# A change to a kernel

A Trainium2 kernel in raw Bass. Each change is traced through the code before it is run; then its result is given, and at the end why.

## The reference

~~~python
import numpy as np
import jax
import jax.numpy as jnp
def _softmax(x, axis=-1):
    return jax.nn.softmax(x, axis=axis)
def _gelu(x):
    return jax.nn.gelu(x, approximate=True)
def _silu(x):
    return jax.nn.silu(x)
def _sigmoid(x):
    return jax.nn.sigmoid(x)
def _layernorm(x, axis=-1, eps=1e-05):
    m = jnp.mean(x, axis=axis, keepdims=True)
    v = jnp.var(x, axis=axis, keepdims=True)
    return (x - m) / jnp.sqrt(v + eps)
def _scatter_add(tgt, idx, src, axis=0):
    return tgt.at[idx].add(src)
def _segment_sum(src, seg, n):
    return jax.ops.segment_sum(src, seg, n)
kernel_name = 'mk_rec_standalone_d1_rec_r8_7edb0b'
def setup_inputs(seed: int=0):
    np.random.seed(seed)
    _w = jnp.asarray
    def _rec_inputs():
        import jax
        import jax.numpy as jnp
        _rk = jax.random.key(seed)
        r_x = -0.000520686 + 1.00062 * jax.random.normal(jax.random.fold_in(_rk, 1), (512, 2, 1024), jnp.float32)
        return r_x
    r_x = _rec_inputs()
    def _L0_rec_setup():
        import jax, jax.numpy as jnp
        import numpy as np
        B, L, D, F = (1024, 2, 1024, 4096)
        key = jax.random.key(seed)
        k1, k2, k3 = jax.random.split(key, 3)
        scale = 1.0 / np.sqrt(D)
        x = jax.random.normal(k1, (B, L, D), dtype=jnp.float32)
        W_enc = jax.random.normal(k2, (L, D, F), dtype=jnp.float32) * scale
        b_enc = jnp.zeros((F,), dtype=jnp.float32)
        W_dec = jax.random.normal(k3, (L, F, D), dtype=jnp.float32) * scale
        b_dec = jnp.zeros((L, D), dtype=jnp.float32)
        return {'x': x, 'W_enc': W_enc, 'b_enc': b_enc, 'W_dec': W_dec, 'b_dec': b_dec}
    _L0_rec_all = _L0_rec_setup()
    _L0_rec_in = {k: v for k, v in _L0_rec_all.items() if k in ('W_enc', 'b_enc', 'W_dec', 'b_dec')}
    del _L0_rec_all
    return {'r_x': r_x, 'L0_rec_W_enc': _L0_rec_in['W_enc'], 'L0_rec_b_enc': _L0_rec_in['b_enc'], 'L0_rec_W_dec': _L0_rec_in['W_dec'], 'L0_rec_b_dec': _L0_rec_in['b_dec']}
def reference(r_x, L0_rec_W_enc, L0_rec_b_enc, L0_rec_W_dec, L0_rec_b_dec):
    import jax
    import jax.numpy as jnp
    def _L0_rec_ref(x, W_enc, b_enc, W_dec, b_dec):
        import jax, jax.numpy as jnp
        import numpy as np
        B, L, D, F = (1024, 2, 1024, 4096)
        f = jax.nn.relu(jnp.einsum('bld,ldf->bf', x, W_enc) + b_enc)
        x_hat = jnp.einsum('bf,lfd->bld', f, W_dec) + b_dec
        return x_hat
    y = _L0_rec_ref(r_x, L0_rec_W_enc, L0_rec_b_enc, L0_rec_W_dec, L0_rec_b_dec)
    return y
_drawn_inputs = setup_inputs
def setup_inputs(seed=0):
    import zlib
    import numpy as np
    out = dict(_drawn_inputs(seed))
    spreads = {'L0_rec_b_enc': (0.0, 0.1), 'L0_rec_b_dec': (0.0, 0.1)}
    factors = {}
    for name, (base, spread) in spreads.items():
        noise = np.random.default_rng([zlib.crc32(name.encode()), seed]).standard_normal(out[name].shape)
        drawn = base * np.exp(spread * noise) if base else spread * noise
        out[name] = jnp.asarray(drawn.astype(out[name].dtype))
    for name, factor in factors.items():
        out[name] = (out[name] * factor).astype(out[name].dtype)
    return out
~~~

## The kernel

This version passes the check below.

~~~python
from contextlib import ExitStack
import concourse.bass as bass
from concourse import mybir
def autoencoder_kernel(nc, xT, w_enc, b_enc, w_dec, b_dec, outT):
    F32 = mybir.dt.float32
    F32R = mybir.dt.float32r
    ACT = mybir.ActivationFunctionType
    ALU = mybir.AluOpType
    P = 128
    K, B = xT.shape
    LAYERS, F, D = w_dec.shape
    HB = B // 2
    C = 512
    PAIRS = 8
    RAW = 4
    WARM = 8
    assert LAYERS == 2 and K == 2 * PAIRS * P and B == 512 and D == 2 * C and F == 8 * C
    RUNS = [("enc1", True, 4, 0), ("enc2", False, 4, 0), ("dec1", False, 2, 0),
            ("dec2", True, 2, 0), ("dec3", True, 2, PAIRS), ("dec4", False, 2, PAIRS)]
    CHUNKS = [(r, kind, four, c, base) for r, (kind, four, n, base) in enumerate(RUNS) for c in range(n)]
    STEPS = len(CHUNKS) * PAIRS
    RUN_FIRST = [PAIRS * next(n for n, ch in enumerate(CHUNKS) if ch[0] == r) for r in range(len(RUNS))]
    RUN_LAST = [PAIRS * max(n for n, ch in enumerate(CHUNKS) if ch[0] == r) for r in range(len(RUNS))]
    FOUR = [CHUNKS[s // PAIRS][2] for s in range(STEPS)]
    BLOCKS = []
    for s in range(STEPS):
        before = BLOCKS[-1][1] if s else 0
        BLOCKS.append((before + 2, before + (4 if FOUR[s] else 3)))
    COPIES = {"enc1": 3, "enc2": 0, "dec1": 3, "dec2": 2, "dec3": 2, "dec4": 0}
    SUMS = {"enc1": 3, "enc2": 4, "dec1": 0, "dec2": 7, "dec3": 7, "dec4": 4}
    COPIED = [sum(COPIES[ch[1]] for ch in CHUNKS[:n]) for n in range(len(CHUNKS) + 1)]
    SUMMED = [sum(SUMS[ch[1]] for ch in CHUNKS[:n]) for n in range(len(CHUNKS) + 1)]
    FREES = {"enc1": [(True, 1), (True, 2), (True, 3), (False, 1)],
             "enc2": [(False, 2), (False, 3), (False, 4)],
             "dec4": [(False, 2), (False, 3), (False, 4)],
             "dec1": [(True, 1), (True, 2), (True, 3)],
             "dec2": [(True, 1), (True, 2), (False, 1), (False, 3)],
             "dec3": [(True, 1), (True, 2), (False, 1), (False, 3)]}
    def dve_sums_of(s):
        return 3 if FOUR[s] else 1
    W_SUMS = [0]
    for s in range(STEPS):
        W_SUMS.append(W_SUMS[-1] + dve_sums_of(s))
    TILE_STEP = [1, 2, 3, 4, 5, 5, 6, 6]
    TILED = [n for n, ch in enumerate(CHUNKS)
             if n and (CHUNKS[n - 1][1] == "enc2" or CHUNKS[n - 1][1] == "dec4")]
    def form_step(r, i):
        return i - 1 if r == 0 else RUN_LAST[r - 1] + i + 2
    FORMS_AT = {}
    for r in range(len(RUNS)):
        for i in range(PAIRS):
            FORMS_AT.setdefault(form_step(r, i), []).append((r, i))
    w_enc = w_enc.rearrange("l d (h f) -> (l d) h f", h=2)
    w_dec = w_dec.rearrange("l f d -> f l d")
    x_pairs = xT.rearrange("(h i p) b -> p i h b", h=2, p=P)
    with ExitStack() as ctx:
        def sbuf(name, shape, dt=F32):
            return ctx.enter_context(nc.sbuf_tensor(name, shape, dt))
        def sem(name):
            return ctx.enter_context(nc.semaphore(name))
        place = sbuf("place", [P, 76, HB])
        forms = sbuf("forms", [P, PAIRS, 2, 4, HB], F32R)
        w_raw = sbuf("w_raw", [P, RAW, 4 * C])
        w_split = sbuf("w_split", [P, 2, 2, 2, 2 * C], F32R)
        s_sum = sbuf("s_sum", [P, 2, HB])
        ident = sbuf("ident", [P, P])
        zeros = sbuf("zeros", [P, C], mybir.dt.bfloat16)
        b_enc_sb = sbuf("b_enc_sb", [P, F // P])
        b_dec_sb = sbuf("b_dec_sb", [P, LAYERS * D // P])
        sums = ctx.enter_context(nc.psum_tensor("sums", [P, 8, C], F32))
        w_loaded = [sem(f"w_loaded{s}") for s in range(RAW)]
        x_loaded = [sem(f"x_loaded{i}") for i in range(PAIRS + 1)]
        bias_loaded = sem("bias_loaded")
        zeros_set = sem("zeros_set")
        ident_set = sem("ident_set")
        w_sums_done = sem("w_sums_done")
        hi_done = sem("hi_done")
        lo_done = sem("lo_done")
        form_begun = sem("form_begun")
        form_summed = sem("form_summed")
        form_hi = sem("form_hi")
        form_lo = sem("form_lo")
        multiplied = sem("multiplied")
        copied = sem("copied")
        summed = sem("summed")
        transposed = sem("transposed")
        tile_out = sem("tile_out")
        tail_out = [sem("tail_out_act"), sem("tail_out_dve")]
        stored = sem("stored")
        T_PLACE = 72
        X_PLACE = [56, 60, 64, 68, 0, 4, T_PLACE, 48]
        X_AGAIN = 0
        def pair_place(r, i):
            if r < 2:
                return (X_AGAIN if r == 1 and i == PAIRS - 1 else X_PLACE[i]), 2
            q = i + RUNS[r][3]
            return (q // 4) * 16 + (q % 4) * 2, 8
        def whole(block):
            return place[:, block:block + 4, :].rearrange("p (m h) b -> p m (h b)", m=2)
        def out_place(n):
            _, kind, _, c, _ = CHUNKS[n]
            if kind in ("enc1", "enc2"):
                a, b = 8 * (1 + 2 * c), 8 * (2 + 2 * c)
                return a, b, a + 4, b + 4
            if c == 0:
                return 64, (T_PLACE if kind == "dec1" else 16), 20, 68
            return 0, 8, 12, 4
        U2, U3 = 24, 28
        OUT_PLACE = 32
        TAIL_BANK = [6, 7, 0, 1, 2, 3, 4, 5]
        def w_pos(s, p, n=1):
            return w_raw[:, s % RAW, p * C:(p + n) * C]
        def split(s, q, part):
            n = 2 if q == 0 or FOUR[s] else 1
            return w_split[:, s % 2, q, part, 0:n * C]
        def banks(p):
            return sums[:, 2 * p:2 * p + 2, :]
        def form_counts(r, i):
            return r * PAIRS + i + 1
        block = ctx.enter_context(nc.Block())
        @block.sync
        def _(sp):
            def load_w(s):
                _, kind, four, c, base = CHUNKS[s // PAIRS]
                i = s % PAIRS + base
                cols = slice(c * C, (c + 1) * C)
                w, half = (w_enc, PAIRS) if kind in ("enc1", "enc2") else (w_dec, 2 * PAIRS)
                if s >= RAW:
                    sp.wait_ge(lo_done, 2 * (s - RAW + 1))
                top, low = i * P, (half + i) * P
                if four:
                    sp.dma_start(w_pos(s, 0, 2).rearrange("p (h f) -> p h f", h=2),
                                 w[top:top + P, :, cols]).then_inc(w_loaded[s % RAW], 16)
                    sp.dma_start(w_pos(s, 2, 2).rearrange("p (h f) -> p h f", h=2),
                                 w[low:low + P, :, cols]).then_inc(w_loaded[s % RAW], 16)
                else:
                    sp.dma_start(w_pos(s, 0), w[top:top + P, 1, cols]).then_inc(w_loaded[s % RAW], 16)
                    sp.dma_start(w_pos(s, 1, 2).rearrange("p (h f) -> p h f", h=2),
                                 w[low:low + P, :, cols]).then_inc(w_loaded[s % RAW], 16)
            def load_x(i, block, loaded):
                sp.dma_start(whole(block), x_pairs[:, i, :, :]).then_inc(loaded, 16)
            def store(e):
                for t in range(8):
                    if e == 0:
                        sp.wait_ge(tile_out, 32 + t + 1)
                    else:
                        sp.wait_ge(tail_out[t % 2], t // 2 + 1)
                    row = (t // 4) * D + e * C + (t % 4) * P
                    src = OUT_PLACE + e * 16 + 2 * t
                    sp.dma_start(outT[row:row + P, :], place[:, src:src + 2, :]).then_inc(stored, 16)
            for s in range(RAW):
                load_x(s, X_PLACE[s], x_loaded[s])
                load_w(s)
            sp.dma_start(b_enc_sb[:], b_enc).then_inc(bias_loaded, 16)
            sp.dma_start(b_dec_sb[:], b_dec).then_inc(bias_loaded, 16)
            for s in range(RAW, PAIRS):
                load_x(s, X_PLACE[s], x_loaded[s])
                load_w(s)
            again = form_step(1, 4) + RAW
            for s in range(PAIRS, STEPS):
                load_w(s)
                if s == again:
                    sp.wait_ge(form_lo, form_counts(1, 4))
                    load_x(PAIRS - 1, X_AGAIN, x_loaded[PAIRS])
            store(0)
            store(1)
            sp.wait_ge(stored, 16 * 16)
        @block.gpsimd
        def _(pool):
            nc.gpsimd.memset(ident[:], 0.0).then_inc(ident_set, 1)
            pool.wait_ge(ident_set, 1)
            nc.gpsimd.affine_select(out=ident[:], in_=ident[:], compare_op=ALU.not_equal, fill=1.0,
                                    base=0, pattern=[[-1, P]], channel_multiplier=1).then_inc(ident_set, 1)
        @block.scalar
        def _(act):
            def hi(s, q):
                act.wait_ge(w_loaded[s % RAW], 32 * (s // RAW + 1))
                act.wait_ge(w_sums_done, W_SUMS[s + 1])
                if s >= 2:
                    act.wait_ge(multiplied, BLOCKS[s - 2][q])
                n = 2 if q == 0 or FOUR[s] else 1
                nc.scalar.copy(split(s, q, 0), w_pos(s, 2 * q, n)).then_inc(hi_done, 1)
            def form_his(r, i):
                at, kh = pair_place(r, i)
                if r < 2:
                    act.wait_ge(x_loaded[PAIRS if r == 1 and i == PAIRS - 1 else i], 16)
                else:
                    act.wait_ge(tile_out, 16 if r < 4 else 32)
                if r > 0:
                    act.wait_ge(multiplied, BLOCKS[RUN_LAST[r - 1] + i][1])
                if RUNS[r][1]:
                    nc.scalar.copy(forms[:, i, 0, 0:3:2, :],
                                   place[:, at:at + kh + 2:kh + 1, :]).then_inc(form_hi, 1)
                    act.wait_ge(form_summed, form_counts(r, i))
                    nc.scalar.copy(forms[:, i, 0, 1:4:2, :], s_sum[:]).then_inc(form_hi, 1)
                else:
                    nc.scalar.copy(forms[:, i, 0, 1, :], place[:, at + kh, :]).then_inc(form_hi, 1)
                    act.wait_ge(form_summed, form_counts(r, i))
                    nc.scalar.copy(forms[:, i, 0, 0:3:2, :], s_sum[:]).then_inc(form_hi, 1)
            def copy_out(n, k):
                kind = CHUNKS[n][1]
                y11, y12, y21, y22 = out_place(n)
                if kind == "enc1":
                    dst, p = [(y11, 0), (y12, 1), (y21, 2)][k]
                    if n >= 2:
                        act.wait_ge(form_lo, form_counts(0, 7) if n == 2 else form_counts(1, 3))
                elif kind == "dec1":
                    dst, p = [(y22, 0), (y11, 1), (y12, 2)][k]
                    if n == 8:
                        act.wait_ge(transposed, 32)
                    else:
                        act.wait_ge(form_lo, form_counts(3, 3))
                else:
                    dst, p = [(U2, 0), (U3, 1)][k]
                    act.wait_ge(form_lo, form_counts(3, PAIRS - 1))
                    act.wait_ge(summed, SUMMED[n])
                act.wait_ge(multiplied, BLOCKS[n * PAIRS + PAIRS - 1][0] - 2 + p + 1)
                nc.scalar.copy(whole(dst), banks(p)).then_inc(copied, 1)
            def tile(t):
                c, j = t // 8, t % 8
                act.wait_ge(transposed, t + 1)
                src = sums[:, 6 + t % 2, :]
                if c < 4:
                    if t == 0:
                        act.wait_ge(bias_loaded, 32)
                        act.wait_ge(form_lo, form_counts(1, PAIRS - 1))
                    at = 16 * c + 2 * j
                    col = (j // 4) * (F // P // 2) + c * 4 + j % 4
                    nc.scalar.activation(place[:, at:at + 2, :], src, ACT.Relu,
                                         bias=b_enc_sb[:, col:col + 1]).then_inc(tile_out, 1)
                else:
                    if t == 32:
                        act.wait_ge(form_lo, form_counts(5, PAIRS - 1))
                    at = OUT_PLACE + 2 * j
                    col = (j // 4) * (D // P) + j % 4
                    nc.scalar.activation(place[:, at:at + 2, :], src, ACT.Identity,
                                         bias=b_dec_sb[:, col:col + 1]).then_inc(tile_out, 1)
            form_his(0, 0)
            for s in range(STEPS):
                n, k = s // PAIRS, s % PAIRS
                hi(s, 0)
                if n and k == 1 and COPIES[CHUNKS[n - 1][1]] > 2:
                    copy_out(n - 1, 2)
                hi(s, 1)
                if n and k == 0 and COPIES[CHUNKS[n - 1][1]] > 1:
                    copy_out(n - 1, 0)
                    copy_out(n - 1, 1)
                for r, i in FORMS_AT.get(s, ()):
                    form_his(r, i)
                for m in TILED:
                    for j in range(8):
                        if s == m * PAIRS + TILE_STEP[j] + 2:
                            tile(TILED.index(m) * 8 + j)
            for j in range(8):
                if TILE_STEP[j] + 2 >= PAIRS:
                    tile(32 + j)
            for j in range(0, 8, 2):
                act.wait_ge(transposed, 40 + j + 1)
                at = OUT_PLACE + 16 + 2 * j
                col = (j // 4) * (D // P) + 4 + j % 4
                nc.scalar.activation(place[:, at:at + 2, :], sums[:, TAIL_BANK[j], :], ACT.Identity,
                                     bias=b_dec_sb[:, col:col + 1]).then_inc(tail_out[0], 1)
        @block.vector
        def _(dve):
            def add(out, a, b, op=ALU.add):
                return nc.vector.tensor_tensor(out, a, b, op)
            def w_sums(s):
                first = W_SUMS[s]
                dve.wait_ge(w_loaded[s % RAW], 32 * (s // RAW + 1))
                dst, src = (1, 0) if FOUR[s] else (0, 2)
                add(w_pos(s, dst), w_pos(s, dst), w_pos(s, src)).then_inc(w_sums_done, 1)
                if not FOUR[s]:
                    return
                dve.wait_ge(w_sums_done, first + 1)
                add(w_pos(s, 3), w_pos(s, 3), w_pos(s, 1)).then_inc(w_sums_done, 1)
                dve.wait_ge(w_sums_done, first + 2)
                add(w_pos(s, 2), w_pos(s, 2), w_pos(s, 3)).then_inc(w_sums_done, 1)
            def lo(s, q):
                dve.wait_ge(hi_done, 2 * s + q + 1)
                n = 2 if q == 0 or FOUR[s] else 1
                add(split(s, q, 1), w_pos(s, 2 * q, n), split(s, q, 0).bitcast(F32),
                    ALU.subtract).then_inc(lo_done, 1)
            def form_sums(r, i):
                at, kh = pair_place(r, i)
                if r < 2:
                    dve.wait_ge(x_loaded[PAIRS if r == 1 and i == PAIRS - 1 else i], 16)
                else:
                    dve.wait_ge(tile_out, 16 if r < 4 else 32)
                if r or i:
                    dve.wait_ge(form_lo, form_counts(r, i) - 1)
                if RUNS[r][1]:
                    add(s_sum[:, 0, :], place[:, at + kh + 1, :], place[:, at + 1, :],
                        ALU.subtract).then_inc(form_begun, 1)
                    dve.wait_ge(form_begun, form_counts(r, i))
                    add(s_sum[:, 1, :], s_sum[:, 0, :], place[:, at, :]).then_inc(form_summed, 1)
                else:
                    add(s_sum[:], place[:, at:at + kh + 1:kh, :], place[:, at + 1:at + kh + 2:kh, :],
                        ALU.subtract).then_inc(form_begun, 1)
                    dve.wait_ge(form_begun, form_counts(r, i))
                    add(s_sum[:, 1, :], s_sum[:, 1, :], s_sum[:, 0, :],
                        ALU.subtract).then_inc(form_summed, 1)
            def form_lo_direct(r, i):
                at, kh = pair_place(r, i)
                dve.wait_ge(form_hi, 2 * form_counts(r, i) - 1)
                if RUNS[r][1]:
                    add(forms[:, i, 1, 0:3:2, :], place[:, at:at + kh + 2:kh + 1, :],
                        forms[:, i, 0, 0:3:2, :].bitcast(F32), ALU.subtract)
                else:
                    add(forms[:, i, 1, 1, :], place[:, at + kh, :],
                        forms[:, i, 0, 1, :].bitcast(F32), ALU.subtract)
            def form_lo_sums(r, i):
                dve.wait_ge(form_hi, 2 * form_counts(r, i))
                which = slice(1, 4, 2) if RUNS[r][1] else slice(0, 3, 2)
                dve.wait_ge(form_summed, form_counts(r, i))
                add(forms[:, i, 1, which, :], s_sum[:], forms[:, i, 0, which, :].bitcast(F32),
                    ALU.subtract).then_inc(form_lo, 1)
            def take_out(n, k):
                kind = CHUNKS[n][1]
                y11, y12, y21, y22 = (whole(at) for at in out_place(n))
                u2, u3 = whole(U2), whole(U3)
                ready = BLOCKS[n * PAIRS + PAIRS - 1][0] - 2
                before = SUMMED[n]
                sub = ALU.subtract
                if k == 1 and before:
                    dve.wait_ge(summed, before)
                if kind == "enc1":
                    dve.wait_ge(copied, COPIED[n] + k)
                    if k == 1:
                        dve.wait_ge(multiplied, ready + 4)
                        op = add(y22, banks(3), y11, sub)
                    elif k == 2:
                        dve.wait_ge(summed, before + 1)
                        op = add(y12, y22, y12, sub)
                    else:
                        op = add(y21, y21, y22, sub)
                elif kind in ("enc2", "dec4"):
                    dve.wait_ge(multiplied, ready + (1 if k <= 2 else k - 1))
                    if k == 1:
                        op = add(y22, y12 if kind == "enc2" else y22, banks(0), sub)
                    elif k == 2:
                        op = add(y21, y21, banks(0))
                    elif k == 3:
                        op = add(y11, y11, banks(1))
                    else:
                        op = add(y12, y12, banks(2))
                else:
                    first = kind == "dec2"
                    if k == 1:
                        dve.wait_ge(copied, COPIED[n])
                        dve.wait_ge(multiplied, ready + 3)
                        op = add(y21, y22 if first else y21, banks(2))
                    elif k == 2:
                        dve.wait_ge(copied, COPIED[n + 1])
                        op = add(y11, y11, u2)
                    elif k == 3:
                        dve.wait_ge(multiplied, ready + 4)
                        op = add(u2, banks(3), u2, sub)
                    elif k == 4:
                        dve.wait_ge(summed, before + 3)
                        op = add(u3, u2, u3, sub)
                    elif k == 5:
                        op = add(y21, y21, u2, sub)
                    elif k == 6:
                        dve.wait_ge(summed, before + 4)
                        op = add(y12, u3, whole(out_place(n - 2)[1]) if first else y12)
                    else:
                        op = add(y22, u3, y22, sub if first else ALU.add)
                op.then_inc(summed, 1)
            nc.vector.memset(zeros[:], 0.0).then_inc(zeros_set, 1)
            form_sums(0, 0)
            w_sums(0)
            form_lo_direct(0, 0)
            form_lo_sums(0, 0)
            for s in range(STEPS):
                n, k = s // PAIRS, s % PAIRS
                kind = CHUNKS[n - 1][1] if n else None
                if k == 1 and kind in ("enc2", "dec4"):
                    for m in range(1, 5):
                        take_out(n - 1, m)
                if k == 1 and kind in ("dec2", "dec3"):
                    take_out(n - 1, 1)
                for r, i in FORMS_AT.get(s, ()):
                    form_sums(r, i)
                if s + 1 < STEPS:
                    w_sums(s + 1)
                lo(s, 0)
                if k == 1 and kind in ("dec2", "dec3"):
                    take_out(n - 1, 2)
                    take_out(n - 1, 3)
                if k == 1 and kind == "enc1":
                    take_out(n - 1, 1)
                lo(s, 1)
                for r, i in FORMS_AT.get(s, ()):
                    form_lo_direct(r, i)
                    form_lo_sums(r, i)
                if k == 1 and kind == "enc1":
                    take_out(n - 1, 2)
                    take_out(n - 1, 3)
                if k in (2, 3) and kind in ("dec2", "dec3"):
                    take_out(n - 1, 2 * k)
                    take_out(n - 1, 2 * k + 1)
            for m in range(1, 5):
                take_out(len(CHUNKS) - 1, m)
            for j in range(1, 8, 2):
                dve.wait_ge(transposed, 40 + j + 1)
                at = OUT_PLACE + 16 + 2 * j
                col = (j // 4) * (D // P) + 4 + j % 4
                nc.vector.tensor_scalar(place[:, at:at + 2, :], sums[:, TAIL_BANK[j], :],
                                        b_dec_sb[:, col:col + 1], None, ALU.add).then_inc(tail_out[1], 1)
        @block.tensor
        def _(pe):
            def multiply(s):
                n, k = s // PAIRS, s % PAIRS
                r, kind, four, c, _ = CHUNKS[n]
                if c == 0:
                    pe.wait_ge(form_lo, form_counts(r, k))
                for p in range(4 if four else 3):
                    q = p // 2
                    if p % 2 == 0:
                        pe.wait_ge(hi_done, 2 * s + q + 1)
                        pe.wait_ge(lo_done, 2 * s + q + 1)
                    if k == 0 and n > 0:
                        old = FREES[CHUNKS[n - 1][1]]
                        if p < len(old):
                            copy, number = old[p]
                            if copy:
                                pe.wait_ge(copied, COPIED[n - 1] + number)
                            else:
                                pe.wait_ge(summed, SUMMED[n - 1] + number)
                        elif kind == "dec2":
                            pe.wait_ge(tile_out, 32)
                    cols = slice((p % 2) * C, (p % 2 + 1) * C)
                    w_hi, w_lo = split(s, q, 0)[:, cols], split(s, q, 1)[:, cols]
                    for m in range(2):
                        out = sums[:, 2 * p + m, :]
                        v_hi = forms[:, k, 0, p, m * P:(m + 1) * P]
                        v_lo = forms[:, k, 1, p, m * P:(m + 1) * P]
                        nc.tensor.matmul(out, v_hi, w_hi, start=k == 0, stop=False)
                        nc.tensor.matmul(out, v_lo, w_hi, start=False, stop=False)
                        last = nc.tensor.matmul(out, v_hi, w_lo, start=False, stop=k == PAIRS - 1)
                    last.then_inc(multiplied, 1)
            def transpose(n, j, bank):
                y11, y12, y21, y22 = out_place(n)
                top, low = (y11, y21) if j < 4 else (y12, y22)
                for b in range(4):
                    at = (top if b < 2 else low) + (b % 2) * 2 + (j % 4) // 2
                    src = place[:, at, (j % 2) * P:(j % 2 + 1) * P]
                    last = nc.tensor.transpose(sums[:, bank, b * P:(b + 1) * P], src, ident[:])
                last.then_inc(transposed, 1)
            pe.wait_ge(zeros_set, 1)
            for _ in range(WARM):
                nc.tensor.matmul(sums[:, 7, :], zeros[:, 0:P], zeros[:], start=True, stop=True)
            for s in range(STEPS):
                n, k = s // PAIRS, s % PAIRS
                multiply(s)
                if n in TILED:
                    for j in range(8):
                        if TILE_STEP[j] == k:
                            t = TILED.index(n) * 8 + j
                            if t == 0:
                                pe.wait_ge(ident_set, 2)
                            if j == 0:
                                pe.wait_ge(summed, SUMMED[n])
                            if t >= 2:
                                pe.wait_ge(tile_out, t - 1)
                            transpose(n - 1, j, 6 + t % 2)
            n = len(CHUNKS) - 1
            for j in range(8):
                pe.wait_ge(summed, SUMMED[n] + (3 if j < 4 else 4))
                if j < 2:
                    pe.wait_ge(tile_out, 38 + j + 1)
                transpose(n, j, TAIL_BANK[j])
def kernel(r_x, L0_rec_W_enc, L0_rec_b_enc, L0_rec_W_dec, L0_rec_b_dec):
    import numpy as np
    import concourse.bacc as bacc
    from concourse.bass_utils import run_bass_kernel_spmd
    x, w_enc, b_enc, w_dec, b_dec = (np.asarray(a) for a in (
        r_x, L0_rec_W_enc, L0_rec_b_enc, L0_rec_W_dec, L0_rec_b_dec))
    batch, layers, width = x.shape
    arrays = {
        "xT": np.ascontiguousarray(x.reshape(batch, layers * width).T),
        "w_enc": np.ascontiguousarray(w_enc),
        "b_enc": np.ascontiguousarray(b_enc.reshape(-1, 128).T),
        "w_dec": np.ascontiguousarray(w_dec),
        "b_dec": np.ascontiguousarray(b_dec.reshape(-1, 128).T),
    }
    nc = bacc.Bacc("TRN2", target_bir_lowering=False, num_devices=1)
    args = [nc.dram_tensor(name, a.shape, mybir.dt.from_np(a.dtype), kind="ExternalInput").ap()
            for name, a in arrays.items()]
    out = nc.dram_tensor("outT", (layers * width, batch), mybir.dt.float32, kind="ExternalOutput").ap()
    autoencoder_kernel(nc, *args, out)
    result = run_bass_kernel_spmd(nc, [arrays], core_ids=[0])
    outT = result.results[0]["outT"]
    return np.ascontiguousarray(outT.T).reshape(batch, layers, width)
~~~

## The check

Each version is built for the chip and then run in the instruction-level simulator with its race detector on. The run must end, and the outputs must be finite and agree with the reference within bounds. A version can fail by a data race, a semaphore race, a deadlock, NaN or inf, wrong values, a read of memory that it has not written, or a refusal by the build. The simulator fills memory that was never written with NaN and refuses most reads of bytes that still belong to an earlier tile.

## Change 1, to the kernel above

~~~diff
--- before.py
+++ after.py
@@ -13,7 +13,7 @@
     C = 512
     PAIRS = 8
     RAW = 4
-    WARM = 8
+    WARM = 12
     assert LAYERS == 2 and K == 2 * PAIRS * P and B == 512 and D == 2 * C and F == 8 * C
     RUNS = [("enc1", True, 4, 0), ("enc2", False, 4, 0), ("dec1", False, 2, 0),
             ("dec2", True, 2, 0), ("dec3", True, 2, PAIRS), ("dec4", False, 2, PAIRS)]
@@ -70,6 +70,9 @@
         sums = ctx.enter_context(nc.psum_tensor("sums", [P, 8, C], F32))
         w_loaded = [sem(f"w_loaded{s}") for s in range(RAW)]
         x_loaded = [sem(f"x_loaded{i}") for i in range(PAIRS + 1)]
+        piece_loaded = [sem(f"piece_loaded{i}") for i in range(4)]
+        begun_hi = sem("begun_hi")
+        begun_lo = sem("begun_lo")
         bias_loaded = sem("bias_loaded")
         zeros_set = sem("zeros_set")
         ident_set = sem("ident_set")
@@ -148,7 +151,15 @@
                     row = (t // 4) * D + e * C + (t % 4) * P
                     src = OUT_PLACE + e * 16 + 2 * t
                     sp.dma_start(outT[row:row + P, :], place[:, src:src + 2, :]).then_inc(stored, 16)
-            for s in range(RAW):
+            first_x, first_w = whole(X_PLACE[0]), slice(0, C)
+            sp.dma_start(first_x[:, 0, :], x_pairs[:, 0, 0, :]).then_inc(piece_loaded[0], 16)
+            sp.dma_start(w_pos(0, 0), w_enc[0:P, 0, first_w]).then_inc(piece_loaded[1], 16)
+            sp.dma_start(first_x[:, 1, :], x_pairs[:, 0, 1, :]).then_inc(piece_loaded[2], 16)
+            sp.dma_start(w_pos(0, 1), w_enc[0:P, 1, first_w]).then_inc(piece_loaded[3], 16)
+            low = slice(PAIRS * P, (PAIRS + 1) * P)
+            sp.dma_start(w_pos(0, 3), w_enc[low, 1, first_w]).then_inc(w_loaded[0], 16)
+            sp.dma_start(w_pos(0, 2), w_enc[low, 0, first_w]).then_inc(w_loaded[0], 16)
+            for s in range(1, RAW):
                 load_x(s, X_PLACE[s], x_loaded[s])
                 load_w(s)
             sp.dma_start(b_enc_sb[:], b_enc).then_inc(bias_loaded, 16)
@@ -182,7 +193,9 @@
                 nc.scalar.copy(split(s, q, 0), w_pos(s, 2 * q, n)).then_inc(hi_done, 1)
             def form_his(r, i):
                 at, kh = pair_place(r, i)
-                if r < 2:
+                if r == 1 and i == 0:
+                    act.wait_ge(form_summed, form_counts(1, 0))
+                elif r < 2:
                     act.wait_ge(x_loaded[PAIRS if r == 1 and i == PAIRS - 1 else i], 16)
                 else:
                     act.wait_ge(tile_out, 16 if r < 4 else 32)
@@ -235,10 +248,21 @@
                     col = (j // 4) * (D // P) + j % 4
                     nc.scalar.activation(place[:, at:at + 2, :], src, ACT.Identity,
                                          bias=b_dec_sb[:, col:col + 1]).then_inc(tile_out, 1)
-            form_his(0, 0)
+            at, kh = pair_place(0, 0)
+            act.wait_ge(piece_loaded[0], 16)
+            nc.scalar.copy(forms[:, 0, 0, 0, :], place[:, at, :]).then_inc(begun_hi, 1)
+            act.wait_ge(piece_loaded[1], 16)
+            nc.scalar.copy(split(0, 0, 0)[:, 0:C], w_pos(0, 0)).then_inc(begun_hi, 1)
+            act.wait_ge(piece_loaded[2], 16)
+            nc.scalar.copy(forms[:, 0, 0, 2, :], place[:, at + kh + 1, :]).then_inc(form_hi, 1)
+            act.wait_ge(form_summed, 1)
+            nc.scalar.copy(forms[:, 0, 0, 1:4:2, :], s_sum[:]).then_inc(form_hi, 1)
+            act.wait_ge(w_sums_done, 1)
+            nc.scalar.copy(split(0, 0, 0)[:, C:2 * C], w_pos(0, 1)).then_inc(hi_done, 1)
             for s in range(STEPS):
                 n, k = s // PAIRS, s % PAIRS
-                hi(s, 0)
+                if s:
+                    hi(s, 0)
                 if n and k == 1 and COPIES[CHUNKS[n - 1][1]] > 2:
                     copy_out(n - 1, 2)
                 hi(s, 1)
@@ -282,7 +306,7 @@
                     ALU.subtract).then_inc(lo_done, 1)
             def form_sums(r, i):
                 at, kh = pair_place(r, i)
-                if r < 2:
+                if r < 2 and r + i > 0:
                     dve.wait_ge(x_loaded[PAIRS if r == 1 and i == PAIRS - 1 else i], 16)
                 else:
                     dve.wait_ge(tile_out, 16 if r < 4 else 32)
@@ -334,7 +358,10 @@
                     else:
                         op = add(y21, y21, y22, sub)
                 elif kind in ("enc2", "dec4"):
-                    dve.wait_ge(multiplied, ready + (1 if k <= 2 else k - 1))
+                    if n < len(CHUNKS) - 1:
+                        dve.wait_ge(multiplied, ready + (1 if k <= 2 else k - 1))
+                    else:
+                        dve.wait_ge(multiplied, BLOCKS[STEPS - 3][1] + 2 * (1 if k <= 2 else k - 1))
                     if k == 1:
                         op = add(y22, y12 if kind == "enc2" else y22, banks(0), sub)
                     elif k == 2:
@@ -367,10 +394,29 @@
                         op = add(y22, u3, y22, sub if first else ALU.add)
                 op.then_inc(summed, 1)
             nc.vector.memset(zeros[:], 0.0).then_inc(zeros_set, 1)
+            at, kh = pair_place(0, 0)
+            dve.wait_ge(begun_hi, 1)
+            add(forms[:, 0, 1, 0, :], place[:, at, :], forms[:, 0, 0, 0, :].bitcast(F32),
+                ALU.subtract).then_inc(begun_lo, 1)
+            dve.wait_ge(begun_hi, 2)
+            add(split(0, 0, 1)[:, 0:C], w_pos(0, 0), split(0, 0, 0)[:, 0:C].bitcast(F32),
+                ALU.subtract).then_inc(begun_lo, 1)
+            dve.wait_ge(piece_loaded[2], 16)
             form_sums(0, 0)
-            w_sums(0)
-            form_lo_direct(0, 0)
+            dve.wait_ge(piece_loaded[3], 16)
+            add(w_pos(0, 1), w_pos(0, 1), w_pos(0, 0)).then_inc(w_sums_done, 1)
+            dve.wait_ge(form_hi, 1)
+            add(forms[:, 0, 1, 2, :], place[:, at + kh + 1, :], forms[:, 0, 0, 2, :].bitcast(F32),
+                ALU.subtract)
             form_lo_sums(0, 0)
+            dve.wait_ge(hi_done, 1)
+            add(split(0, 0, 1)[:, C:2 * C], w_pos(0, 1), split(0, 0, 0)[:, C:2 * C].bitcast(F32),
+                ALU.subtract).then_inc(lo_done, 1)
+            dve.wait_ge(w_loaded[0], 32)
+            dve.wait_ge(w_sums_done, 1)
+            add(w_pos(0, 3), w_pos(0, 3), w_pos(0, 1)).then_inc(w_sums_done, 1)
+            dve.wait_ge(w_sums_done, 2)
+            add(w_pos(0, 2), w_pos(0, 2), w_pos(0, 3)).then_inc(w_sums_done, 1)
             for s in range(STEPS):
                 n, k = s // PAIRS, s % PAIRS
                 kind = CHUNKS[n - 1][1] if n else None
@@ -383,7 +429,8 @@
                     form_sums(r, i)
                 if s + 1 < STEPS:
                     w_sums(s + 1)
-                lo(s, 0)
+                if s:
+                    lo(s, 0)
                 if k == 1 and kind in ("dec2", "dec3"):
                     take_out(n - 1, 2)
                     take_out(n - 1, 3)
@@ -409,14 +456,19 @@
                                         b_dec_sb[:, col:col + 1], None, ALU.add).then_inc(tail_out[1], 1)
         @block.tensor
         def _(pe):
-            def multiply(s):
+            def multiply(s, products):
                 n, k = s // PAIRS, s % PAIRS
                 r, kind, four, c, _ = CHUNKS[n]
-                if c == 0:
+                if c == 0 and s > 0:
                     pe.wait_ge(form_lo, form_counts(r, k))
-                for p in range(4 if four else 3):
+                for p in products:
                     q = p // 2
-                    if p % 2 == 0:
+                    if s == 0 and p == 0:
+                        pe.wait_ge(begun_lo, 2)
+                    elif s == 0 and p == 1:
+                        pe.wait_ge(form_lo, 1)
+                        pe.wait_ge(lo_done, 1)
+                    elif p % 2 == 0:
                         pe.wait_ge(hi_done, 2 * s + q + 1)
                         pe.wait_ge(lo_done, 2 * s + q + 1)
                     if k == 0 and n > 0:
@@ -452,7 +504,11 @@
                 nc.tensor.matmul(sums[:, 7, :], zeros[:, 0:P], zeros[:], start=True, stop=True)
             for s in range(STEPS):
                 n, k = s // PAIRS, s % PAIRS
-                multiply(s)
+                if s < STEPS - 2:
+                    multiply(s, range(4 if FOUR[s] else 3))
+                elif s == STEPS - 2:
+                    multiply(s, [0])
+                    multiply(s + 1, [0])
                 if n in TILED:
                     for j in range(8):
                         if TILE_STEP[j] == k:
@@ -465,7 +521,12 @@
                                 pe.wait_ge(tile_out, t - 1)
                             transpose(n - 1, j, 6 + t % 2)
             n = len(CHUNKS) - 1
+            multiply(STEPS - 2, [1])
+            multiply(STEPS - 1, [1])
+            multiply(STEPS - 2, [2])
             for j in range(8):
+                if j == 4:
+                    multiply(STEPS - 1, [2])
                 pe.wait_ge(summed, SUMMED[n] + (3 if j < 4 else 4))
                 if j < 2:
                     pe.wait_ge(tile_out, 38 + j + 1)
~~~

### Trace

1. The diff, hunk by hunk.
- `WARM` goes from 8 to 12: more zero matmuls into PSUM bank 7.
- New semaphores: `piece_loaded[0..3]`, `begun_hi`, `begun_lo`.
- SP: step 0's x and weight loads become six DMAs. The x halves go to `piece_loaded[0]` and `[2]`, weights 0 and 1 to `[1]` and `[3]`, and weights 3 and 2 to `w_loaded[0]`. The loop starts at `range(1, RAW)`.
- `form_his`: (1,0) waits on `form_summed` instead of `x_loaded[0]`.
- ACT prologue: `form_his(0, 0)` and `hi(0, 0)` are written out in pieces.
- `form_sums`: its condition becomes `r < 2 and r + i > 0`.
- `take_out`: the last chunk has new `multiplied` thresholds.
- DVE prologue: step 0's subtractions and weight sums are written out, and `lo(0, 0)` is skipped in the loop.
- PE: `multiply` takes a list of products, step 0 has special waits, and the last two steps are interleaved with the tail.

2. SP prologue. `first_x[:, 0, :]` is half of `whole(56)`, blocks 56 and 57; `first_x[:, 1, :]` is blocks 58 and 59. Does this match what is read? `pair_place(0, 0)` gives `at=56, kh=2`, so the first ACT copy reads block 56 after `piece_loaded[0]`, and the third reads block 59 after `piece_loaded[2]`. Weight pieces 0 and 1 are layer 0's top rows with h=0 and h=1, and pieces 2 and 3 the low rows, the same layout that `load_w(0)` gave. `w_loaded[0]` still receives 32 for step 0, so `w_loaded[s % RAW] >= 32 * (s // RAW + 1)` keeps its arithmetic. Every piece has one writer.

3. Which increments of `x_loaded[0]` remain? `load_x` is now called for s=1..3, then 4..7, and once with `x_loaded[PAIRS]`. None of these passes `x_loaded[0]`, so it stays at 0 for the whole run. Any surviving wait on it must be found.

4. ACT's uses of `x_loaded[0]`: `form_his(0, 0)` is gone, and `form_his(1, 0)` takes the new branch `act.wait_ge(form_summed, form_counts(1, 0))`, which is 9. That side is closed.

5. DVE's uses: `form_sums(r, i)` now reads
`if r < 2 and r + i > 0: dve.wait_ge(x_loaded[...], 16)`
`else: dve.wait_ge(tile_out, 16 if r < 4 else 32)`.
For (1,0), `r + i` is 1, so the first branch waits for `x_loaded[0] >= 16`. By step 3 nothing ever raises it. That wait, met at `form_step(1, 0)` = RUN_LAST[0] + 2 = 26, cannot be met.

6. The first call is `form_sums(0, 0)`, with `r + i` = 0. The condition is false, so control goes to the `else`, which belongs to the whole condition: `dve.wait_ge(tile_out, 16)`. Was this skipped on purpose? The explicit `dve.wait_ge(piece_loaded[2], 16)` stands just before the call, but it does not replace the wait inside. DVE therefore waits for 16 output tiles before its first form sum.

7. Who raises `tile_out`? Only `tile(t)` on ACT. `TILED` is the chunks after `enc2` or `dec4`: with 16 chunks it is 5, 6, 7, 8 and 15. The earliest call is at s = 5*8 + 1 + 2 = 43. ACT reaches the loop only after its prologue, which contains `act.wait_ge(form_summed, 1)`. `form_summed` rises only in the second add of `form_sums`, behind DVE's wait. So ACT waits on DVE and DVE waits on ACT.

8. The start, run by hand. SP issues the pieces. ACT makes `begun_hi` 1, then 2. DVE writes the two low parts, making `begun_lo` 2, passes `piece_loaded[2]`, and stops at `tile_out >= 16` with `tile_out` at 0. ACT makes the third copy, `form_hi` 1, and stops at `form_summed >= 1`. PE warms up, passes `begun_lo >= 2`, issues product 0 of step 0, and stops at `form_lo >= 1`. SP reaches `load_w(4)` and stops at `lo_done >= 2`. No engine can move; Pool only prepares `ident`. This holds on every schedule.

9. PE's first product before that point: it reads `forms[:, 0, 0, 0, :]`, its low part and `split(0, 0, ·)[:, 0:C]`. `begun_lo >= 2` comes after both low writes, and the second DVE add waited for `begun_hi >= 2`, after both high writes. Everything is written first. Bank 7 in the warm-up is separate from banks 0 and 1.

10. The tail. PE issues (126,0), (127,0), (126,1), (127,1), (126,2), (127,2). The new `take_out` thresholds are `BLOCKS[125][1]` + 2, + 4, + 6, and products 0, 1 and 2 of both steps are complete at exactly those counts. Could transposes 0 to 3 wait on an unissued product? They need `summed` + 3, which needs + 4, already issued. Transpose 4 comes after `multiply(127, [2])`. `w_split` holds steps 126 and 127 in slots 0 and 1 and nothing later overwrites them. Banks 6, 7, 0 and 1 for j<4 are clear of banks 4 and 5, where product 2 is still being summed. The tail count closes.

11. Legality of the new operands: the DVE adds read SBUF only, the ACT copies write the float32r buffers as before, and PSUM use keeps its shape. Nothing printed suggests a build refusal ahead of the stall.

12. Weighing. The cycle in steps 6 and 7 is certain and is met in the prologue. The unsatisfiable wait on `x_loaded[0]` for (1,0) is a second fault of the same kind, reached only later. No race or bad read comes before the stop. The forecast is a deadlock at DVE's first `form_sums`.

Verdict before the run: it deadlocks (chance of passing: 2 in 100).

### Result

The version deadlocked.

~~~text
DeadlockException: Deadlock detected!
simulate(): machine quiescent with 11 timeline(s) still parked — deadlock:
  Core 0: ACT waits for DVE, DVE waits for ACT.
  Core 0: ACT is stuck at I-496 (TensorCopy, kernel.py:259): form_summed (Sem126) is 0 and must be >= 1. DVE I-1926 (TensorTensor, kernel.py:290) would add 1, but comes 1 instruction after I-1924, where DVE is stuck; 47 more instructions would add to it.
  Core 0: DVE is stuck at I-1924 (TensorTensor, kernel.py:290): tile_out (Sem133) is 0 and must be >= 16. ACT I-945 (Activation, kernel.py:242) would add 1, but comes 233 instructions after I-496, where ACT is stuck; 39 more instructions would add to it.
  Core 0: PL is stuck at I-7155 (EventSemaphore, just after kernel.py:183): barrier_Pool_Activation_PE_DVE_SP_gather (Sem96) is 0 and must be >= 4. ACT I-7146 (Drain, just after kernel.py:285) would add 1, but comes 739 instructions after I-496, where ACT is stuck; 3 more instructions would add to it.
  Core 0: PE is stuck at I-3603 (EventSem
~~~

## Trying a fix

Steps 5 to 7 found it: DVE I-1924 sits at tile_out 0 of 16, ACT I-496 at form_summed 0 of 1. The repair must free (0,0) from both waits and, since x_loaded[0] is never raised, (1,0) too; earlier waits already cover its pieces.

~~~diff
--- before.py
+++ after.py
@@ -307,7 +307,7 @@
             def form_sums(r, i):
                 at, kh = pair_place(r, i)
-                if r < 2 and r + i > 0:
+                if r < 2 and i > 0:
                     dve.wait_ge(x_loaded[PAIRS if r == 1 and i == PAIRS - 1 else i], 16)
-                else:
+                elif r >= 2:
                     dve.wait_ge(tile_out, 16 if r < 4 else 32)
                 if r or i:
~~~

For pair 0 DVE has passed piece_loaded[2] and, through begun_hi, ACT's wait on piece_loaded[0], so both halves are ordered before either read, in run 0 and again in run 1. Later runs keep their tile_out wait. The prologue counts close at form_hi 2, w_sums_done 3 and lo_done 2. The reordered tail now runs for the first time and is the remaining risk; its multiplied thresholds match the issue order. Chance of passing: 92 in 100.

The patched version passed the check.

The run confirms the repair in the simulator; the patched version was not run on a chip. It cures the fault, adds no order and gives up nothing of the change. Both mends ran together, so neither is proven alone. The forecast's "lo_done 2" is not a prologue count: the prologue raises it to 1, and `lo(0, 1)` in the loop makes it 2. Waiting for `piece_loaded[2]` inside `form_sums` for pair 0 would serve too.

## Why change 1 failed

The rule comes from the code: a wait can never be met when its only increments lie behind another wait that needs what the waiter issues only after its own wait. Before the change, the plain `if r < 2:` kept the first call out of the `else`, and `load_x` still raised the semaphore that both runs wait on for pair 0. A chip would hang too, since the engines follow the same semaphores; the Trainium skill's page on debugging hangs names unsatisfiable waits as a usual cause. That is not run.

The trace in hindsight. The forecast of a deadlock was right. Steps 6 and 7 decided it, and they hold.

Step 5's second fault, the wait on `x_loaded[0]` for (1,0), was not reached by the failing run. The patched version has no such wait for pair 0 in either run, and it passed, though no run met that fault by itself. The tail of step 10, which the failing run never reached, ran to the end in the patched version with the thresholds +2, +4 and +6.

To carry over. When a first case is excluded from an `if` because its wait was moved elsewhere, check which wait the `else` then gives it. When a load is split onto new semaphores, also look for every remaining wait on the old one.
